# A change to a kernel

A Trainium2 kernel in Tile for eight cores. Each change is traced through the code before it is run; then its result is given, and at the end why.

## The inputs

From the reference program:

~~~python
kernel_name = 'mk_prb_d2_jaxref_r8_2739e7'
~~~

The reference program's inputs, by name, type and shape, before any split over the cores:

~~~text
L0_attn_hidden_states: bfloat16 [4, 512, 256]
L0_attn_w_qkv: bfloat16 [768, 256]
L0_attn_b_qkv: bfloat16 [768]
L0_attn_w_out: bfloat16 [256, 256]
L0_attn_b_out: bfloat16 [256]
L0_ffn_gate_weight: bfloat16 [16, 256]
L0_ffn_w_gate: bfloat16 [16, 256, 176]
L0_ffn_w_up: bfloat16 [16, 256, 176]
L0_ffn_w_down: bfloat16 [16, 176, 256]
L0_ffn_ws_gate: bfloat16 [256, 352]
L0_ffn_ws_up: bfloat16 [256, 352]
L0_ffn_ws_down: bfloat16 [352, 256]
L1_attn_w_qkv: bfloat16 [384, 256]
L1_attn_b_qkv: bfloat16 [384]
L1_attn_w_out: bfloat16 [256, 256]
L1_attn_b_out: bfloat16 [256]
L1_ffn_W1: bfloat16 [7, 256, 256]
L1_ffn_Wg: bfloat16 [7, 256, 256]
L1_ffn_W2: bfloat16 [7, 256, 256]
L1_ffn_Ws1: bfloat16 [256, 256]
L1_ffn_Wsg: bfloat16 [256, 256]
L1_ffn_Ws2: bfloat16 [256, 256]
L1_ffn_gate_w: bfloat16 [256, 7]
L1_ffn_gate_b: bfloat16 [7]
L1_ffn_biases: bfloat16 [7]
~~~

## The kernel

This version passes the check below. Parts that the changes do not touch are left out, as marked.

~~~python
from contextlib import ExitStack
import concourse.bass as bass
from concourse import mybir
from concourse.libnrt import (
    PhysicalAddress,
    get_dma_mask_from_physical,
    logical_to_physical_core_id,
)
F32 = mybir.dt.float32
BF16 = mybir.dt.bfloat16
U8 = mybir.dt.uint8
I32 = mybir.dt.int32
F16 = mybir.dt.float16
ALU = mybir.AluOpType
ACTF = mybir.ActivationFunctionType
AX = mybir.AxisListType
ET = mybir.EngineType
GROUPS = [list(range(8))]
EPS = 1e-5
OFF = 72.0
DEN_MAX = 1.0e34
def input_shard_spec():
    return {"L0_attn_hidden_states": (("core_a", "core_b"), None, None)}
def _route(arm, rank):
    phys = logical_to_physical_core_id(arm.logical - arm.logical % 8 + rank)
    pa = PhysicalAddress.from_phys(phys)
    return pa, get_dma_mask_from_physical(arm.pa.phys, phys)
def kernel(tc, ins, outs):
    with ExitStack() as es:
        _build(tc, ins, outs, es)
def _build(tc, ins, outs, es):
    nc = tc.nc
    cst = es.enter_context(tc.sbuf_pool(name="cst", bufs=1))
    wk = es.enter_context(tc.sbuf_pool(name="wk", bufs=2))
    ps = es.enter_context(tc.psum_pool(name="ps", bufs=1))
    es.enter_context(tc.manual_schedule(engines={ET.PE, ET.DVE, ET.Activation}))
    def st(shape, dt, name):
        return cst.tile(shape, dt, name=name, tag=name)
    def psum_t(shape, dt=F32):
        return ps.tile(shape, dt, name="pt", tag="t", bufs=1)
    def psum_m(shape, dt=F32):
        return ps.tile(shape, dt, name="pm", tag="m", bufs=1)
    def psum_a(shape, dt=F32):
        return ps.tile(shape, dt, name="pa", tag="acc", bufs=1)
    def psum_b(shape, dt=F32):
        return ps.tile(shape, dt, name="pb", tag="accb", bufs=1)
    def psum_s(shape, dt=F32):
        return ps.tile(shape, dt, name="pss", tag="s", bufs=2)
    mm = nc.tensor.matmul
    peer = st([128, 2, 2, 128], F16, "peer")
    gat = st([128, 2, 7, 256], BF16, "gat")
    cc = es.enter_context(tc.collective(replica_groups=GROUPS, shared_outs=[peer[:], gat[:]], sems=4))
    recv0, recv1, rva, rvb = cc.sems
    dr = es.enter_context(tc.tile_pool(name="dr", bufs=1, space=bass.MemoryType.DRAM))
    V, S, G, T = nc.vector, nc.scalar, nc.gpsimd, nc.tensor
# ... lines 56 to 64 left out
    S.dma_start(out=wq0[:], in_=ins["L0_attn_w_qkv"].rearrange("(c p) h -> p c h", p=128))
    b0row = st([128, 128], BF16, "b0row")
    V.memset(b0row[:], 0.0)
    S.dma_start(out=b0row[0:6, :], in_=ins["L0_attn_b_qkv"].rearrange("(c p) -> c p", p=128))
# ... lines 69 to 85 left out
    for i in range(4):
        e0, e1 = eb[i : i + 2]
        for dst, name in ((wg, "L0_ffn_w_gate"), (wu, "L0_ffn_w_up")):
# ... lines 89 to 93 left out
        if i == 0:
# ... lines 95 to 97 left out
            nc.sync.dma_start(out=wsd[0:96, 2, :], in_=ins["L0_ffn_ws_down"][256:352, :])
        c0, c1 = cb[i : i + 2]
        nc.sync.dma_start(out=wd[:, c0:c1, :], in_=wd_v[:, c0:c1, :])
        if i == 1:
            w1q = st([128, 3, 256], BF16, "w1q")
# ... lines 103 to 106 left out
    nc.sync.dma_start(out=gw1[:], in_=ins["L1_ffn_gate_w"].rearrange("(k p) e -> p k e", p=128))
    brow = st([128, 4, 32], BF16, "brow")
    bo1 = st([128, 256], BF16, "bo1")
    bv1 = st([128, 64], BF16, "bv1")
    gb1 = st([128, 7], BF16, "gb1")
    bs1 = st([128, 7], BF16, "bs1")
    V.memset(brow[:], 0.0)
    b1 = ins["L1_attn_b_qkv"][:]
    for a in range(2):
        nc.sync.dma_start(
            out=brow[4 * a : 4 * a + 4, :, 0:8],
            in_=b1[128 * a : 128 * a + 128].rearrange("(r j d) -> j r d", r=4, j=4),
        )
    nc.sync.dma_start(out=brow[8:10, :, 0:8], in_=b1[256:320].rearrange("(a r d) -> a r d", a=2, r=4))
    nc.sync.dma_start(out=gb1[:], in_=ins["L1_ffn_gate_b"][:].partition_broadcast(128))
    nc.sync.dma_start(out=bs1[:], in_=ins["L1_ffn_biases"][:].partition_broadcast(128))
    nc.sync.dma_start(out=bv1[:], in_=b1[320:384].partition_broadcast(128))
    W1 = st([128, 8, 2, 256], BF16, "W1")
    Wg = st([128, 8, 2, 256], BF16, "Wg")
    W2 = st([128, 8, 2, 256], BF16, "W2")
    for dst, name in ((W1, "L1_ffn_Ws1"), (Wg, "L1_ffn_Wsg"), (W2, "L1_ffn_Ws2")):
        nc.sync.dma_start(out=dst[:, 7, :, :], in_=ins[name].rearrange("(k p) f -> p k f", p=128))
    for dst, name in ((W1, "L1_ffn_W1"), (Wg, "L1_ffn_Wg"), (W2, "L1_ffn_W2")):
        nc.sync.dma_start(out=dst[:, 0:7, :, :], in_=ins[name].rearrange("e (k p) f -> p e k f", p=128))
    nc.sync.dma_start(out=bo1[:], in_=ins["L1_attn_b_out"][:].partition_broadcast(128))
    id32 = st([128, 128], F32, "id32")
    id16 = st([128, 128], F16, "id16")
    idb = st([128, 128], BF16, "idb")
    idm = st([128, 128], BF16, "idm")
    def ident(t, v):
        G.memset(t[:], 0.0)
        G.affine_select(
            out=t[:], in_=t[:], compare_op=ALU.not_equal, fill=v, base=0, pattern=[[-1, 128]], channel_multiplier=1
        )
    ident(id16, 1.0)
    ident(idb, 1.0)
    ident(id32, 1.0)
    nhalf = st([128, 2], F32, "nhalf")
    V.memset(nhalf[:], -0.5)
    ve = [st([128, 2], F32, f"ve{i}") for i in range(2)]
    col8 = st([128, 1], F32, "col8")
# ... lines 148 to 154 left out
    bd = st([128, 4, 32], BF16, "bd")
    def bn(src, t, stt, i):
        V.bn_stats(stt[:, i, :], src[:, t, :])
    def rstd(i, c=slice(0, 2)):
        V.tensor_scalar(ve[i][:, c], mv[i][:, c, 1], EPS, None, ALU.add)
        G.tensor_tensor(rs[i][:, c], ve[i][:, c], nhalf[:, c], ALU.pow)
    def norm_to(dst, src, mv, rs, t, i):
        V.tensor_scalar(dst[:, t, :], src[:, t, :], mv[:, i, 0:1], rs[:, i : i + 1], ALU.subtract, ALU.mult)
    xn = st([128, 4, 256], F16, "xn")
# ... lines 164 to 166 left out
    A = st([128, 2, 256], F16, "A")
# ... lines 168 to 205 left out
    for lo, hi in ((0, 768), (768, 1792), (1792, 2816)):
        v = sel[:, lo:hi]
        G.memset(v, 1.0)
        G.affine_select(
            out=v, in_=v, compare_op=ALU.is_ge, fill=0.0, base=lo, pattern=[[1, hi - lo]], channel_multiplier=-176
        )
        G.affine_select(
            out=v, in_=v, compare_op=ALU.is_ge, fill=0.0, base=175 - lo, pattern=[[-1, hi - lo]],
            channel_multiplier=176,
        )
# ... lines 216 to 220 left out
    ident(idm, 1.0 / 64)
    mpad = [st([128, 4, 128], BF16, f"mpad{i}") for i in range(2)]
    for t in mpad:
        G.memset(t[:], 0.0)
    wqp = st([128, 2, 8, 128], BF16, "wqp")
    G.memset(wqp[:], 0.0)
    wkp = st([128, 2, 2, 128], BF16, "wkp")
    G.memset(wkp[:], 0.0)
    vp = st([128, 4, 8, 9], BF16, "vp")
    G.memset(vp[:], 1.0)
    kM = st([128, 2, 4, 512], F16, "kM")
    ksM = st([128, 2, 4, 128], F16, "ksM")
    def x_transposes(hv):
        pt = psum_t([128, 2, 2, 128], F16)
        for t in range(2):
            for k in range(2):
                T.transpose(pt[:, k, t, :], xn[:, 2 * hv + t, 128 * k : 128 * k + 128], id16[:])
        V.tensor_copy(xnT[:, :, 256 * hv : 256 * hv + 256], pt[:].rearrange("p k t c -> p k (t c)"))
    def transpose2(dst, src, psum, cp):
        pt = psum([128, 2, 2, 128], BF16)
        for oc in range(2):
            for k in range(2):
                T.transpose(pt[:, k, oc, :], src[:, oc, 128 * k : 128 * k + 128], idb[:])
        cp(dst[:], pt[:].rearrange("p k o c -> p k (o c)"))
    x_transposes(0)
    pkb = psum_b([128, 2])
    for h2 in range(2):
        for o in range(2):
            mm(pkb[:, h2 : h2 + 1], wq0[:, 2 + o, 128 * h2 : 128 * h2 + 128], b0c[:, o : o + 1], start=o == 0, stop=o == 1)
    V.tensor_scalar(kb[:], pkb[:], 1.0 / 16, None, ALU.mult)
    ptm = psum_m([128, 2, 256])
    for h2 in range(2):
        for h1 in range(2):
# ... lines 254 to 259 left out
    def gate_w():
        pt = psum_t([128, 2, 128])
        for qt in range(2):
            mm(pt[:, qt, :], Wz[:, qt, :], id16[:], start=True, stop=True)
        V.tensor_copy(WT0[:], pt[:].rearrange("p q c -> p (q c)"))
    def m0_mm():
        pm_ = psum_t([128, 2, 256])
        for h1 in range(2):
            for o in range(2):
                mm(pm_[:, h1, :], wq0[:, 4 + o, 128 * h1 : 128 * h1 + 128], woT[:, o, :], start=o == 0, stop=o == 1)
        S.copy(M0[:], pm_[:])
    def rb_mm():
        pb = psum_t([128, 256])
        for o in range(2):
            mm(pb[:], b0c[:, 4 + o : 5 + o].to_broadcast([128, 128]), woT[:, o, :], start=o == 0, stop=o == 1)
        V.tensor_tensor(rb0[:], pb[:], bo0[:], ALU.add)
        for t in range(2):
            G.tensor_tensor(xr[:, t, :], xa[:, t, :], rb0[:], ALU.add)
    PT0 = st([128, 4, 256], F16, "PT0")
    ctxT0 = st([128, 2, 256], F16, "ctxT0")
    def pt_trans(qt):
        pt = psum_t([128, 4, 128], F16)
        for kt in range(4):
            T.transpose(pt[:, kt, :], P0[:, qt, 128 * kt : 128 * kt + 128], id16[:])
        S.copy(PT0[:, :, 128 * qt : 128 * qt + 128], pt[:])
    def ctx_mm():
        pt = psum_t([128, 2, 256])
        for h in range(2):
            for kt in range(4):
                mm(pt[:, h, :], xn[:, kt, 128 * h : 128 * h + 128], PT0[:, kt, :], start=kt == 0, stop=kt == 3)
        S.copy(ctxT0[:], pt[:])
    def up_mm(s, wgate, wup, cols, rhs, tok):
        for which, w in ((0, wgate), (1, wup)):
            for ci, (c, n) in enumerate(cols):
                for k in range(2):
                    mm(s[0:n, which, ci, tok], w(k, c, n), rhs(k), start=k == 0, stop=k == 1)
# ... lines 296 to 300 left out
    def acc_of(qt):
        if acc0[qt] is None:
            acc0[qt] = ps.tile([128, 256], F32, name=f"acc0{qt}", tag=("acc", "accb")[qt], bufs=1)
        return acc0[qt]
    def att_out():
        for qt in range(2):
            for h in range(2):
                mm(acc_of(qt)[:], ctxT0[:, h, 128 * qt : 128 * qt + 128], M0[:, h, :],
                   start=not st0[qt], stop=False, skip_group_check=True)
                st0[qt] = True
    def up0(i):
# ... lines 312 to 321 left out
        if i < 2:
            sl = wk.tile([128, 2, 256], F32, name="sl2", tag="e1th", bufs=2)
            S.activation(sl[0:n, 0:nn, :], s[0:n, 0, 0:nn, :], ACTF.Tanh, scale=0.5)
        else:
            sl = wk.tile([128, 2, 256], F16, name="sl", tag="e0sl", bufs=3)
            S.activation(sl[0:n, 0:nn, :], s[0:n, 0, 0:nn, :], ACTF.Silu)
        pairs[i] = (s, sl, n, nn)
    def t0(i):
        s, sl, n, nn = pairs[i]
        t = wk.tile([128, 2, 256], F16, name="tt", tag="e0tt", bufs=5)
        if i < 2:
            w = wk.tile([128, 2, 256], F32, name="w2", tag="e1w", bufs=2)
# ... lines 334 to 340 left out
        else:
            V.tensor_tensor(t[:], s[:, 1, :, :], sl[:], ALU.mult)
        pairs[i] = t
    def wb0(i):
        wb = psum_m([128, 2, 256])
        for ci in range(2):
            c = 256 * (i - 2) + 128 * ci
            mm(wb[:, ci, :], sel[:, c : c + 128], WT0[:], start=True, stop=True)
        a = wk.tile([128, 2, 256], F16, name="aa", tag="e0aa", bufs=11)
        V.tensor_tensor(a[:], wb[:], pairs[i][:], ALU.mult)
        pairs[i] = a
    def down0(i, qt, last=False):
        if i == 0:
            ch = [(wsd[:, 0, :], 128), (wsd[:, 1, :], 128)]
        elif i == 1:
            ch = [(wsd[0:96, 2, :], 96)]
        else:
            ch = [(wd[:, 2 * i - 4, :], 128), (wd[:, 2 * i - 3, :], 128)]
        for ci, (w, n) in enumerate(ch):
            mm(acc_of(qt)[:], pairs[i][0:n, ci, 128 * qt : 128 * qt + 128], w,
               start=not st0[qt], stop=last and ci == len(ch) - 1, skip_group_check=True)
            st0[qt] = True
    wv1 = st([128, 2, 64], BF16, "wv1")
    bq1 = st([128, 8], F32, "bq1")
    bk1 = st([128, 2], F32, "bk1")
    w1oT = st([128, 2, 256], BF16, "w1oT")
    ones1 = st([128, 1], BF16, "ones1")
    V.memset(ones1[:], 1.0)
    gw1f = st([128, 2, 7], F32, "gw1f")
    def prep_q():
        pt = psum_t([128, 2, 3, 128], BF16)
        for k in range(2):
            for oc in range(3):
                T.transpose(pt[:, k, oc, :], w1q[:, oc, 128 * k : 128 * k + 128], idb[:])
        for k in range(2):
            for a in range(2):
                S.copy(
                    wqp[:, k, 4 * a : 4 * a + 4, :].rearrange("p j (r e) -> p j r e", r=4)[:, :, :, 0:8],
                    pt[:, k, a, :].rearrange("p (r j d) -> p j r d", r=4, j=4),
                )
            S.copy(
                wkp[:, k, :, :].rearrange("p a (r e) -> p a r e", r=4)[:, :, :, 0:8],
                pt[:, k, 2, 0:64].rearrange("p (a r d) -> p a r d", a=2, r=4),
            )
        S.copy(wv1[:], pt[:, :, 2, 64:128])
    def prep_b():
        pt = psum_t([128, 10])
        mm(pt[:], brow[:].rearrange("p r e -> p (r e)"), idb[:, 0:10], start=True, stop=True)
        V.tensor_copy(bq1[:], pt[:, 0:8])
        V.scalar_tensor_tensor(bk1[:], col8[:].to_broadcast([128, 2]), 64.0, pt[:, 8:10], ALU.mult, ALU.add)
        V.tensor_copy(gw1f[:], gw1[:])
        V.tensor_scalar(offc[:], col8[:], -OFF * 8.0 ** 0.5 / 64, None, ALU.mult)
    def prep_bd():
        pt = psum_t([128, 128])
        mm(pt[:], ones8[:], bdsel[:].rearrange("p r e -> p (r e)"), start=True, stop=True)
        V.tensor_copy(bd[:].rearrange("p r e -> p (r e)"), pt[:])
    up0(0)
    up0(1)
    t0(0)
    pg = psum_t([128, 2, 16], BF16)
    for k in range(2):
        T.transpose(pg[:, k, :], gw0[:, 128 * k : 128 * k + 128], idb[0:16, 0:16])
    V.tensor_copy(gT0[:], pg[:])
    p32 = psum_m([128, 2, 2, 128], F32)
    for t in range(2):
        for k in range(2):
            T.transpose(p32[:, k, t, :], xn32[:, t, 128 * k : 128 * k + 128], id32[:])
    S.copy(xnT32[:], p32[:].rearrange("p k t c -> p k (t c)"))
    P0 = st([128, 2, 512], F16, "P0")
    nm0 = st([128, 2], F32, "nm0")
    sm0 = st([128, 2], F32, "sm0")
    psc = [psum_b([128, 512]), psum_t([128, 512])]
    for qt in range(2):
        for k in range(2):
            mm(psc[qt][:], tmpT[:, k, 128 * qt : 128 * qt + 128], xnT[:, k, :], start=k == 0, stop=k == 1)
    t0(1)
    for qt in range(2):
# ... lines 418 to 420 left out
    for qt in range(2):
# ... lines 422 to 431 left out
    for qt in range(2):
        V.max(mx0[:, qt, :], lg0[:, qt, :])
    V.tensor_scalar(ng0[:], mx0[:, :, 0], -1.0, None, ALU.mult)
    for qt in range(2):
# ... lines 436 to 438 left out
    for qt in range(2):
        V.tensor_scalar(P0[:, qt, :], P0[:, qt, :], sm0[:, qt : qt + 1], None, ALU.mult)
    V.reciprocal(sg0[:], sg0[:])
    for qt in range(2):
        V.scalar_tensor_tensor(Wt0[:, qt, :], lg0[:, qt, :], mx0[:, qt, 3:4], ex0[:, qt, :], ALU.is_ge, ALU.mult)
        V.tensor_scalar(Wz[:, qt, 0:16], Wt0[:, qt, :], sg0[:, qt : qt + 1], None, ALU.mult)
    NP = 13
    HOLD = 6
# ... lines 447 to 481 left out
    for i in range(HOLD, HOLD + 2):
        down0(i, 1)
    down0(NP - 1, 0, last=True)
    x1 = st([128, 2, 256], F32, "x1")
    y32 = st([128, 2, 256], F32, "y32")
    yT32 = st([128, 2, 2, 128], F32, "yT32")
    yT = st([128, 2, 2, 128], F16, "yT")
    qT = st([128, 2, 4, 256], F16, "qT")
    kT = st([128, 2, 512], F16, "kT")
    SC = 8.0 ** -0.5
    post = {}
    turn = [0]
    tail = []
    def nb(shape, dt=F32):
        turn[0] = (turn[0] + 1) % 3
        if tail and turn[0] == 2:
            turn[0] = 0
        return (psum_m, psum_b, psum_t)[turn[0]](shape, dt)
    def x1_stats(t):
        V.tensor_tensor(x1[:, t, :], acc0[t][:], xr[:, t, :], ALU.add)
        bn(x1, t, stt[0], t)
        V.bn_aggr(mv[0][:, t, :], stt[0][:, t, :])
        rstd(0, slice(t, t + 1))
    def y_norm(t):
        V.tensor_scalar(y32[:, t, :], x1[:, t, :], mv[0][:, t, 0:1], rs[0][:, t : t + 1], ALU.subtract, ALU.mult)
        G.tensor_tensor(x1[:, t, :], x1[:, t, :], bo1[:], ALU.add)
    def y_trans(t, cp):
        pt = psum_m([128, 2, 128], F32)
        for k in range(2):
            T.transpose(pt[:, k, :], y32[:, t, 128 * k : 128 * k + 128], id32[:])
        cp(yT[:, t, :, :], pt[:])
        S.copy(yT32[:, t, :, :], pt[:])
    def send(t, dst, sem):
        for arm in tc.SwitchCoreId([ET.Pool], n=128):
            pa_, mask = _route(arm, (arm.logical % 8) ^ 1)
            cc.remote_dma(dst, yT[:, t, :, :], remote_sem=sem, pid=pa_.pnc, routing_id=pa_.rid, dma_engine_mask=mask)
    def q_proj(t, a, psum, eng):
        pq = psum([128, 4, 128])
        for j in range(4):
            for k in range(2):
                mm(pq[:, j, :], wqp[:, k, 4 * a + j, :], yT[:, t, k, :], start=k == 0, stop=k == 1)
        dst = qT[:, a, :, 128 * t : 128 * t + 128]
        if eng is V:
            V.tensor_tensor(dst, pq[:], bq1[:, 4 * a : 4 * a + 4].unsqueeze(2).to_broadcast([128, 4, 128]), ALU.add)
        else:
            for j in range(4):
                S.activation(dst[:, j, :], pq[:, j, :], ACTF.Identity, bias=bq1[:, 4 * a + j : 4 * a + j + 1])
    sq = st([128, 2, 512], BF16, "sq")
    nw = st([128, 2, 128], F32, "nw")
    mk = st([128, 2, 128], U8, "mk")
    ks = st([128, 2, 128], F16, "ks")
    bdm = bd[:].rearrange("p r e -> p (r e)")
    def blk(b):
        return slice(128 * b, 128 * b + 128)
    def k_mm(src, t, b, psum, eng):
        p = psum([128, 2, 128])
        for a in range(2):
            for k in range(2):
                mm(p[:, a, :], wkp[:, k, a, :], src[:, t, k, :], start=k == 0, stop=k == 1)
        for a in range(2):
            S.activation(sq[:, a, blk(b)], p[:, a, :], ACTF.Square, bias=bk1[:, a : a + 1])
        if eng is V:
            V.tensor_tensor(kT[:, :, blk(b)], p[:], bk1[:].unsqueeze(2).to_broadcast([128, 2, 128]), ALU.add)
        else:
            for a in range(2):
                S.activation(kT[:, a, blk(b)], p[:, a, :], ACTF.Identity, bias=bk1[:, a : a + 1])
    def challenge(b, psum):
        pn = psum([128, 2, 128])
        for a in range(2):
            mm(pn[:, a, :], bdm, sq[:, a, blk(b)], start=True, stop=True)
        if b == 0:
            S.copy(nw[:], pn[:])
            S.copy(ks[:], kT[:, :, blk(0)])
            return
        V.tensor_tensor(mk[:], pn[:], nw[:], ALU.is_ge)
        V.copy_predicated(ks[:], mk[:], kT[:, :, blk(b)])
        if b < 3:
            V.tensor_tensor(nw[:], pn[:], nw[:], ALU.max)
    def v_proj(src, hv, psum):
        p = psum([128, 2, 64])
        for t in range(2):
            for k in range(2):
                mm(p[:, t, :], src[:, t, k, :], wv1[:, k, :], start=k == 0, stop=k == 1)
        V.tensor_tensor(
            vp[:, 2 * hv : 2 * hv + 2, :, 0:8], p[:].rearrange("p t (g d) -> p t g d", g=8),
            bv1[:].rearrange("p (g d) -> p g d", g=8).unsqueeze(1).to_broadcast([128, 2, 8, 8]), ALU.add,
        )
    lg1 = st([128, 2, 7], F32, "lg1")
# ... lines 570 to 578 left out
    lgp = []
    def gate1_mm(qt, psum):
        if qt == 0:
            lgp.append(psum([128, 2, 8]))
        for k in range(2):
            mm(lgp[0][:, qt, 0:7], yT32[:, qt, k, :], gw1f[:, k, :], start=k == 0, stop=k == 1)
    def gate1_lg():
        V.tensor_tensor(lg1[:], lgp[0][:, :, 0:7], gb1[:].unsqueeze(1).to_broadcast([128, 2, 7]), ALU.add)
        V.tensor_reduce(ng1[:], lg1[:], AX.X, ALU.max, negate=True)
    def gate1_exp():
        for qt in range(2):
            S.activation(ex1[:, qt, :], lg1[:, qt, :], ACTF.Exp, bias=ng1[:, qt : qt + 1], accum_out=s1[:, qt : qt + 1])
    def gate1_b():
        V.reciprocal(s1[:], s1[:])
        for qt in range(2):
            V.tensor_scalar(pr1[:, qt, :], ex1[:, qt, :], s1[:, qt : qt + 1], None, ALU.mult)
        V.tensor_tensor(bp1[:, :, 0:7], pr1[:], bs1[:].unsqueeze(1).to_broadcast([128, 2, 7]), ALU.add)
    def gate1_c():
        for qt in range(2):
            V.max(mx1[:, qt, :], bp1[:, qt, :])
        for qt in range(2):
            V.scalar_tensor_tensor(
                Wt1[:, qt, :], bp1[:, qt, 0:7], mx1[:, qt, 2:3], pr1[:, qt, :], ALU.is_ge, ALU.mult,
                accum_out=w1s[:, qt : qt + 1],
            )
    def gate1_d():
        V.reciprocal(w1s[:], w1s[:])
        for qt in range(2):
            V.tensor_scalar(Wz1[:, qt, 0:7], Wt1[:, qt, :], w1s[:, qt : qt + 1], 0.5, ALU.mult, ALU.mult)
# ... lines 608 to 610 left out
    def tt_of(e):
        if e not in tt1:
            tt1[e] = wk.tile([128, 2, 256], BF16, name="tt1", tag="e0aa", bufs=11)
        return tt1[e]
# ... lines 615 to 617 left out
    def up1_mm(e, toks):
        if e not in ups:
            ups[e] = psum_s([128, 2, 2, 256])
        for t in toks:
            up_mm(
                ups[e], lambda k, c, n: W1[:, e, k, c : c + n], lambda k, c, n: Wg[:, e, k, c : c + n],
                [(0, 128), (128, 128)], (lambda k: yT[:, :, k, :]) if t is None else (lambda k: yT[:, t, k, :]),
                slice(0, 256) if t is None else slice(128 * t, 128 * t + 128),
            )
    def act1(e):
        s = ups[e]
        sl = wk.tile([128, 2, 256], BF16, name="sl7", tag="sl7", bufs=2)
        up = wk.tile([128, 2, 256], BF16, name="up7", tag="up7", bufs=2)
        S.activation(sl[:], s[:, 0, :, :], ACTF.Silu)
        S.activation(up[:], s[:, 1, :, :], ACTF.Copy, scale=1.0 if e == 7 else 2.0)
        G.tensor_tensor(tt_of(e)[:], sl[:], up[:], ALU.mult)
    def half1(n, e, ci):
        s = nb([128, 2, 256])
        for which, wt in ((0, W1), (1, Wg)):
            for k in range(2):
                mm(s[:, which, :], wt[:, e, k, 128 * ci : 128 * ci + 128], yT[:, :, k, :], start=k == 0, stop=k == 1)
        def rest():
            th = wk.tile([128, 256], F32, name="thh", tag="e1thh", bufs=2)
            w = wk.tile([128, 256], F32, name="wh", tag="e1wh", bufs=2)
            S.activation(th[:], s[:, 0, :], ACTF.Tanh, scale=0.5)
            V.scalar_tensor_tensor(w[:], th[:], 1.0, s[:, 0, :], ALU.add, ALU.mult)
            V.tensor_tensor(tt_of(e)[:, ci, :], s[:, 1, :], w[:], ALU.mult)
            if ci == 1:
                ready(e)
        post.setdefault(n + 1, []).append(rest)
    def wb1(psum):
        pt = psum([128, 2, 128])
        for qt in range(2):
            mm(pt[:, qt, :], Wz1[:, qt, :], idb[:], start=True, stop=True)
        V.tensor_copy(WT1[:], pt[0:8, :, :].rearrange("p q c -> p (q c)"))
        ups["w"] = True
        wdr = dr.tile([8, 256], BF16, name="wdr")
        nc.sync.dma_start(out=wdr[:], in_=WT1[:])
        nc.sync.dma_start(
            out=WB1[:].rearrange("p e t -> p (e t)"),
            in_=wdr[0:7, :].rearrange("e t -> (e t)").partition_broadcast(128),
        )
    a1s = {}
    held = []
    def ready(e):
        held.append(e)
        if "w" in ups:
            for x in held:
                mul1(x)
            held.clear()
    def mul1(e):
        if e < 7:
            G.tensor_tensor(tt1[e][:], tt1[e][:], WB1[:, e, :].unsqueeze(1).to_broadcast([128, 2, 256]), ALU.mult)
        a1s[e] = tt1[e][:]
    def down1(e, last=False):
        if accs[0] is None:
            accs[0] = ps.tile([128, 2, 256], F32, name="acc1", tag="acc", bufs=1)
        for ci in range(2):
            for qt in range(2):
                mm(accs[0][:, qt, :], a1s[e][:, ci, 128 * qt : 128 * qt + 128], W2[:, e, ci, :],
                   start=not started[0], stop=last and ci == 1 and qt == 1, skip_group_check=True)
                started[0] = True
    units = [(0, 0), (0, 1), (1, 0), (1, 1)]
    PTs = {}
    sps = {}
    avs = {}
    ctx1 = st([128, 2, 256], F16, "ctx1")
    ctxT = st([128, 2, 2, 128], F16, "ctxT")
    rcs = st([128, 8, 2, 4], F32, "rcs")
    rm = st([128, 2], F32, "rm")
    xo = st([128, 2, 256], BF16, "xo")
    def max_first(r, psum):
        p = psum([128, 4, 128])
        for j in range(4):
            mm(p[:, j, :], qT[32 * r : 32 * r + 32, 0, j, 0:128], ks[32 * r : 32 * r + 32, 0, :], start=True, stop=True)
        V.tensor_reduce(mpad[0][:, :, 32 * r + 8], p[:], AX.X, ALU.max, negate=True)
    def max_part(u, j):
        qt, a = units[u]
        p = nb([128, 4, 128])
        mm(p[:], qT[:, a, j, 128 * qt : 128 * qt + 128], ksM[:, a, :, :], start=True, stop=True)
        V.tensor_reduce(mpad[u % 2][:, j, 8::32], p[:], AX.X, ALU.max, negate=True)
    def mask_k(hv, rs_):
        for r in rs_:
            pr = slice(32 * r, 32 * r + 32)
            G.tensor_copy(kM[pr, :, r, 256 * hv : 256 * hv + 256], kT[pr, :, 256 * hv : 256 * hv + 256])
    def mask_ks():
        for r in range(4):
            pr = slice(32 * r, 32 * r + 32)
            G.tensor_copy(ksM[pr, :, r, :], ks[pr, :, :])
    def shift_add(u, pr, off, psum=nb):
        qt, a = units[u]
        pt = psum([128, 4, 128])
        for j in range(4):
            mm(pt[:, j, :], mpad[u % 2][:, j, :], idm[:], start=True, stop=True)
        qv = qT[pr, a, :, 128 * qt : 128 * qt + 128]
        if off:
            V.scalar_tensor_tensor(qv, pt[pr], offc[pr, 0:1], qv, ALU.add, ALU.add)
        else:
            V.tensor_tensor(qv, pt[pr], qv, ALU.add)
    def st_mm(n):
        st_, kt = divmod(n, 4)
        u, rp = divmod(st_, 2)
        qt, a = units[u]
        if kt == 0:
            PTs[st_] = wk.tile([128, 4, 2, 4, 128], BF16, name="PT", tag="PT", bufs=2)
        p = psum_s([128, 2, 512])
        for ri in range(2):
            r = 2 * rp + ri
            pr = slice(32 * r, 32 * r + 32) if u == 0 else slice(0, 128)
            km = kT[pr, a, blk(kt)] if u == 0 else kM[:, a, r, blk(kt)]
            mm(p[:, ri, :], km, qT[pr, a, :, 128 * qt : 128 * qt + 128], start=True, stop=True)
        sps[n] = p
    def exp(n):
        S.activation(
            PTs[n // 4][:, n % 4, :, :, :], sps.pop(n)[:].rearrange("p r (j q) -> p r j q", j=4), ACTF.Exp, scale=SC
        )
    def av(s, ri):
        u, rp = divmod(s, 2)
        a = units[u][1]
        if ri == 0:
            avs[s] = nb([128, 2, 4, 9])
        for j in range(4):
            for kt in range(4):
                mm(avs[s][:, ri, j, :], PTs[s][:, kt, ri, j, :], vp[:, kt, 4 * a + 2 * rp + ri, :],
                   start=kt == 0, stop=kt == 3)
    def av_kt(s, kt, psum):
        u, rp = divmod(s, 2)
        a = units[u][1]
        if kt == 0:
            avs[s] = psum([128, 2, 4, 9])
        for ri in range(2):
            for j in range(4):
                mm(avs[s][:, ri, j, :], PTs[s][:, kt, ri, j, :], vp[:, kt, 4 * a + 2 * rp + ri, :],
                   start=kt == 0 and ri == 0 and j == 0, stop=kt == 3, skip_group_check=True)
    def av_fin(s):
        u, rp = divmod(s, 2)
        qt, a = units[u]
        pt = avs.pop(s)
        rc = rcs[:, s, :, :]
        V.reciprocal(rc, pt[:, :, :, 8])
        g0 = 4 * a + 2 * rp
        dst = ctx1[:, qt, 32 * g0 : 32 * g0 + 64].rearrange("p (r j d) -> p r j d", r=2, j=4)
        V.tensor_tensor(dst, pt[:, :, :, 0:8], rc.unsqueeze(3).to_broadcast([128, 2, 4, 8]), ALU.mult)
    def warm(n):
        p = ps.tile([128, 512], F32, name="wrm", tag="acc", bufs=1)
        for i in range(n):
            mm(p[:], idb[:], W1[:, 7, :, :], start=True, stop=True)
    def moe_add():
        for qt in range(2):
            V.tensor_tensor(x1[:, qt, :], accs[0][:, qt, :], x1[:, qt, :], ALU.add)
    po = {}
    def out_t(qt):
        pt = nb([128, 2, 128], F16)
        for k in range(2):
            T.transpose(pt[:, k, :], ctx1[:, qt, 128 * k : 128 * k + 128], id16[:])
        V.tensor_copy(ctxT[:, qt, :, :], pt[:])
    def out_mm(qt):
        po[qt] = nb([128, 256])
        for k in range(2):
            mm(po[qt][:], ctxT[:, qt, k, :], w1oT[:, k, :], start=k == 0, stop=k == 1)
    def out_add(qt):
        V.tensor_tensor(xo[:, qt, :], po.pop(qt)[:], x1[:, qt, :], ALU.add)
    x1_stats(0)
    for i in range(HOLD + 2, NP):
        down0(i, 1, last=i == NP - 1)
    y_norm(0)
    y_trans(0, S.copy)
    send(0, peer[:, 0, :, :], recv0)
    x1_stats(1)
    k_mm(yT, 0, 0, psum_b, S)
    challenge(0, psum_t)
    warm(1)
    y_norm(1)
    y_trans(1, V.tensor_copy)
    send(1, peer[:, 1, :, :], recv1)
    cc.wait_inc(recv0, 16, acquire=[peer[:, 0, :, :]])
    cc.wait_inc(recv1, 16, acquire=[peer[:, 1, :, :]])
    k_mm(yT, 1, 1, psum_b, S)
    k_mm(peer, 0, 2, psum_t, S)
    challenge(1, psum_m)
    up1_mm(7, [None])
    challenge(2, psum_b)
    k_mm(peer, 1, 3, psum_m, V)
    q_proj(0, 0, psum_a, S)
    act1(7)
    challenge(3, psum_t)
    up1_mm(0, [None])
    act1(0)
    S.preload_act_table(ACTF.Exp)
    mask_ks()
    max_first(0, psum_m)
    max_first(1, psum_b)
    warm(3)
    shift_add(0, slice(0, 64), True, psum_t)
    q_proj(0, 1, psum_m, S)
    gate1_mm(0, psum_b)
    gate1_mm(1, None)
    warm(1)
    gate1_lg()
    mul1(7)
    allp = slice(0, 128)
    fill = {
        0: [lambda n: max_first(2, nb), lambda n: max_first(3, nb), lambda n: v_proj(yT, 0, nb), lambda n: warm(2)],
        1: [lambda n: shift_add(0, slice(64, 128), True), lambda n: v_proj(peer, 1, nb), lambda n: warm(2),
            lambda n: gate1_exp()],
        2: [lambda n: max_part(1, 0), lambda n: warm(2), lambda n: mask_k(0, range(4)), lambda n: mask_k(1, range(4))],
        3: [lambda n: max_part(1, 1), lambda n: q_proj(1, 0, nb, V)],
        4: [lambda n: max_part(1, 2), lambda n: down1(7)],
        5: [lambda n: max_part(1, 3)],
        6: [lambda n: shift_add(1, allp, True), lambda n: q_proj(1, 1, nb, V)],
        7: [lambda n: half1(n, 1, 0)],
        8: [lambda n: gate1_b(), lambda n: half1(n, 1, 1)],
        9: [lambda n: max_part(2, 0), lambda n: gate1_c()],
        10: [lambda n: max_part(2, 1), lambda n: gate1_d(), lambda n: half1(n, 2, 0)],
        11: [lambda n: wb1(nb), lambda n: ready(0)],
        12: [lambda n: max_part(2, 2), lambda n: half1(n, 2, 1)],
        13: [lambda n: max_part(2, 3)],
        14: [lambda n: shift_add(2, allp, True), lambda n: half1(n, 3, 0)],
        15: [lambda n: half1(n, 3, 1)],
        16: [lambda n: max_part(3, 0), lambda n: down1(0)],
        17: [lambda n: half1(n, 4, 0)],
        18: [lambda n: max_part(3, 1), lambda n: down1(1)],
        19: [lambda n: half1(n, 4, 1)],
        20: [lambda n: max_part(3, 2), lambda n: half1(n, 5, 0)],
        21: [lambda n: max_part(3, 3), lambda n: down1(2)],
        22: [lambda n: shift_add(3, allp, True), lambda n: half1(n, 5, 1)],
        23: [lambda n: half1(n, 6, 0)],
        24: [lambda n: half1(n, 6, 1), lambda n: down1(3)],
        25: [lambda n: out_t(0), lambda n: down1(4)],
        26: [lambda n: down1(5)],
        27: [lambda n: out_mm(0)],
        28: [lambda n: down1(6, last=True), lambda n: moe_add(), lambda n: out_add(0)],
    }
    st_mm(0)
    for n in range(32):
        exp(n)
        if n < 31:
            st_mm(n + 1)
        for f in post.get(n, []):
            f()
        if n == 28:
            tail.append(1)
        if n in (28, 29):
            av(6, n - 28)
            if n == 29:
                av_fin(6)
        elif 4 <= n < 28 and n % 4 in (1, 2):
            av(n // 4 - 1, n % 4 - 1)
            if n % 4 == 2:
                av_fin(n // 4 - 1)
        for f in fill.get(n, []):
            f(n)
        if n >= 29:
            av_kt(7, n - 29, psum_t)
        if n == 31:
            V.tensor_reduce(rm[:, 0:1], rcs[:, 0:7, :, :].rearrange("p s r j -> p (s r j)"), AX.X, ALU.min)
    av_kt(7, 3, None)
    av_fin(7)
    out_t(1)
    f01 = st([128, 2], BF16, "f01")
    fi = st([1, 1], I32, "fi")
    V.tensor_reduce(rm[:, 1:2], rcs[:, 7, :, :].rearrange("p r j -> p (r j)"), AX.X, ALU.min)
    V.tensor_scalar(f01[:], rm[:], 1.0 / DEN_MAX, None, ALU.is_lt)
    pf = nb([1, 2])
    mm(pf[:], ones1[:], f01[:], start=True, stop=True)
    out_mm(1)
    with nc.allow_low_precision("counts of at most 256"):
        V.tensor_reduce(fi[:], pf[:], AX.X, ALU.add)
    out_add(1)
    bad = nc.values_load(
        fi[:], engines=(ET.PE, ET.DVE, ET.Activation, ET.Pool, ET.SP), min_val=0, max_val=256
    )
    with tc.If(bad > 0, preferred_fallthrough_block=False):
        for u in range(4):
            qt, a = units[u]
# ... lines 893 to 932 left out
~~~

## The check

Each version is built for the chip and then run in the instruction-level simulator with its race detector on. The run must end, and the outputs must be finite and agree with the reference within bounds. A version can fail by a data race, a semaphore race, a deadlock, NaN or inf, wrong values, a read of memory that it has not written, or a refusal by the build. The simulator fills memory that was never written with NaN and refuses most reads of bytes that still belong to an earlier tile. Tile gives a tile its slot at its first write; tiles of one tag take their slots in the order in which the code first writes them, while other ready work may be reordered; a deadlock over slots is found when the kernel is built.

## Change 1, to the kernel above

~~~diff
--- before.py
+++ after.py
@@ -118,6 +118,7 @@
             in_=b1[128 * a : 128 * a + 128].rearrange("(r j d) -> j r d", r=4, j=4),
         )
     nc.sync.dma_start(out=brow[8:10, :, 0:8], in_=b1[256:320].rearrange("(a r d) -> a r d", a=2, r=4))
+    c89 = st([128, 1], F32, "c89")
     nc.sync.dma_start(out=gb1[:], in_=ins["L1_ffn_gate_b"][:].partition_broadcast(128))
     nc.sync.dma_start(out=bs1[:], in_=ins["L1_ffn_biases"][:].partition_broadcast(128))
     nc.sync.dma_start(out=bv1[:], in_=b1[320:384].partition_broadcast(128))
@@ -229,7 +230,7 @@
     vp = st([128, 4, 8, 9], BF16, "vp")
     G.memset(vp[:], 1.0)
     kM = st([128, 2, 4, 512], F16, "kM")
-    ksM = st([128, 2, 4, 128], F16, "ksM")
+    ksM = st([128, 2, 4, 64], F16, "ksM")
     def x_transposes(hv):
         pt = psum_t([128, 2, 2, 128], F16)
         for t in range(2):
@@ -361,8 +362,6 @@
                start=not st0[qt], stop=last and ci == len(ch) - 1, skip_group_check=True)
             st0[qt] = True
     wv1 = st([128, 2, 64], BF16, "wv1")
-    bq1 = st([128, 8], F32, "bq1")
-    bk1 = st([128, 2], F32, "bk1")
     w1oT = st([128, 2, 256], BF16, "w1oT")
     ones1 = st([128, 1], BF16, "ones1")
     V.memset(ones1[:], 1.0)
@@ -384,10 +383,8 @@
             )
         S.copy(wv1[:], pt[:, :, 2, 64:128])
     def prep_b():
-        pt = psum_t([128, 10])
-        mm(pt[:], brow[:].rearrange("p r e -> p (r e)"), idb[:, 0:10], start=True, stop=True)
-        V.tensor_copy(bq1[:], pt[:, 0:8])
-        V.scalar_tensor_tensor(bk1[:], col8[:].to_broadcast([128, 2]), 64.0, pt[:, 8:10], ALU.mult, ALU.add)
+        V.tensor_reduce(c89[:], id32[:, 8:10], AX.X, ALU.add)
+        V.tensor_scalar(brow[:, :, 8], c89[:].to_broadcast([128, 4]), 64.0, None, ALU.mult)
         V.tensor_copy(gw1f[:], gw1[:])
         V.tensor_scalar(offc[:], col8[:], -OFF * 8.0 ** 0.5 / 64, None, ALU.mult)
     def prep_bd():
@@ -497,35 +494,41 @@
         if tail and turn[0] == 2:
             turn[0] = 0
         return (psum_m, psum_b, psum_t)[turn[0]](shape, dt)
-    def x1_stats(t):
+    def x1_bn(t):
         V.tensor_tensor(x1[:, t, :], acc0[t][:], xr[:, t, :], ALU.add)
         bn(x1, t, stt[0], t)
+    def x1_rstd(t):
         V.bn_aggr(mv[0][:, t, :], stt[0][:, t, :])
         rstd(0, slice(t, t + 1))
     def y_norm(t):
         V.tensor_scalar(y32[:, t, :], x1[:, t, :], mv[0][:, t, 0:1], rs[0][:, t : t + 1], ALU.subtract, ALU.mult)
+    def x1_bias(t):
         G.tensor_tensor(x1[:, t, :], x1[:, t, :], bo1[:], ALU.add)
     def y_trans(t, cp):
         pt = psum_m([128, 2, 128], F32)
         for k in range(2):
             T.transpose(pt[:, k, :], y32[:, t, 128 * k : 128 * k + 128], id32[:])
         cp(yT[:, t, :, :], pt[:])
-        S.copy(yT32[:, t, :, :], pt[:])
+        return lambda: S.copy(yT32[:, t, :, :], pt[:])
     def send(t, dst, sem):
         for arm in tc.SwitchCoreId([ET.Pool], n=128):
             pa_, mask = _route(arm, (arm.logical % 8) ^ 1)
             cc.remote_dma(dst, yT[:, t, :, :], remote_sem=sem, pid=pa_.pnc, routing_id=pa_.rid, dma_engine_mask=mask)
+    browm = brow[:].rearrange("p r e -> p (r e)")
+    def bias_mm(p, c, n):
+        mm(p[:], browm, idb[:, c : c + n].unsqueeze(2).to_broadcast([128, n, 128]),
+           start=True, stop=False, skip_group_check=True)
     def q_proj(t, a, psum, eng):
         pq = psum([128, 4, 128])
+        bias_mm(pq, 4 * a, 4)
         for j in range(4):
             for k in range(2):
-                mm(pq[:, j, :], wqp[:, k, 4 * a + j, :], yT[:, t, k, :], start=k == 0, stop=k == 1)
+                mm(pq[:, j, :], wqp[:, k, 4 * a + j, :], yT[:, t, k, :], start=False, stop=k == 1, skip_group_check=True)
         dst = qT[:, a, :, 128 * t : 128 * t + 128]
         if eng is V:
-            V.tensor_tensor(dst, pq[:], bq1[:, 4 * a : 4 * a + 4].unsqueeze(2).to_broadcast([128, 4, 128]), ALU.add)
+            V.tensor_copy(dst, pq[:])
         else:
-            for j in range(4):
-                S.activation(dst[:, j, :], pq[:, j, :], ACTF.Identity, bias=bq1[:, 4 * a + j : 4 * a + j + 1])
+            S.copy(dst, pq[:])
     sq = st([128, 2, 512], BF16, "sq")
     nw = st([128, 2, 128], F32, "nw")
     mk = st([128, 2, 128], U8, "mk")
@@ -535,28 +538,33 @@
         return slice(128 * b, 128 * b + 128)
     def k_mm(src, t, b, psum, eng):
         p = psum([128, 2, 128])
+        bias_mm(p, 8, 2)
         for a in range(2):
             for k in range(2):
-                mm(p[:, a, :], wkp[:, k, a, :], src[:, t, k, :], start=k == 0, stop=k == 1)
-        for a in range(2):
-            S.activation(sq[:, a, blk(b)], p[:, a, :], ACTF.Square, bias=bk1[:, a : a + 1])
+                mm(p[:, a, :], wkp[:, k, a, :], src[:, t, k, :], start=False, stop=k == 1, skip_group_check=True)
+        S.activation(sq[:, :, blk(b)], p[:], ACTF.Square)
         if eng is V:
-            V.tensor_tensor(kT[:, :, blk(b)], p[:], bk1[:].unsqueeze(2).to_broadcast([128, 2, 128]), ALU.add)
+            V.tensor_copy(kT[:, :, blk(b)], p[:])
         else:
-            for a in range(2):
-                S.activation(kT[:, a, blk(b)], p[:, a, :], ACTF.Identity, bias=bk1[:, a : a + 1])
+            S.copy(kT[:, :, blk(b)], p[:])
     def challenge(b, psum):
         pn = psum([128, 2, 128])
         for a in range(2):
             mm(pn[:, a, :], bdm, sq[:, a, blk(b)], start=True, stop=True)
         if b == 0:
-            S.copy(nw[:], pn[:])
-            S.copy(ks[:], kT[:, :, blk(0)])
-            return
-        V.tensor_tensor(mk[:], pn[:], nw[:], ALU.is_ge)
-        V.copy_predicated(ks[:], mk[:], kT[:, :, blk(b)])
-        if b < 3:
-            V.tensor_tensor(nw[:], pn[:], nw[:], ALU.max)
+            V.tensor_copy(nw[:], pn[:])
+            V.tensor_copy(ks[:], kT[:, :, blk(0)])
+        elif b < 3:
+            beat(pn[:], kT[:, :, blk(b)], 128, True)
+        else:
+            for h in range(2):
+                c = slice(384 + 64 * h, 448 + 64 * h)
+                beat(pn[:, :, 64 * h : 64 * h + 64], kT[:, :, c], 64, h == 0)
+    def beat(norm, keys, n, keep):
+        V.tensor_tensor(mk[:, :, 0:n], norm, nw[:, :, 0:n], ALU.is_ge)
+        V.copy_predicated(ks[:, :, 0:n], mk[:, :, 0:n], keys)
+        if keep:
+            V.tensor_tensor(nw[:, :, 0:n], norm, nw[:, :, 0:n], ALU.max)
     def v_proj(src, hv, psum):
         p = psum([128, 2, 64])
         for t in range(2):
@@ -636,15 +644,15 @@
         for which, wt in ((0, W1), (1, Wg)):
             for k in range(2):
                 mm(s[:, which, :], wt[:, e, k, 128 * ci : 128 * ci + 128], yT[:, :, k, :], start=k == 0, stop=k == 1)
+        th = wk.tile([128, 256], F32, name="thh", tag="e1thh", bufs=2)
+        S.activation(th[:], s[:, 0, :], ACTF.Tanh, scale=0.5)
         def rest():
-            th = wk.tile([128, 256], F32, name="thh", tag="e1thh", bufs=2)
             w = wk.tile([128, 256], F32, name="wh", tag="e1wh", bufs=2)
-            S.activation(th[:], s[:, 0, :], ACTF.Tanh, scale=0.5)
             V.scalar_tensor_tensor(w[:], th[:], 1.0, s[:, 0, :], ALU.add, ALU.mult)
             V.tensor_tensor(tt_of(e)[:, ci, :], s[:, 1, :], w[:], ALU.mult)
             if ci == 1:
                 ready(e)
-        post.setdefault(n + 1, []).append(rest)
+        post.setdefault(n, []).append(rest)
     def wb1(psum):
         pt = psum([128, 2, 128])
         for qt in range(2):
@@ -669,10 +677,10 @@
         if e < 7:
             G.tensor_tensor(tt1[e][:], tt1[e][:], WB1[:, e, :].unsqueeze(1).to_broadcast([128, 2, 256]), ALU.mult)
         a1s[e] = tt1[e][:]
-    def down1(e, last=False):
+    def down1(e, last=False, cis=(0, 1)):
         if accs[0] is None:
             accs[0] = ps.tile([128, 2, 256], F32, name="acc1", tag="acc", bufs=1)
-        for ci in range(2):
+        for ci in cis:
             for qt in range(2):
                 mm(accs[0][:, qt, :], a1s[e][:, ci, 128 * qt : 128 * qt + 128], W2[:, e, ci, :],
                    start=not started[0], stop=last and ci == 1 and qt == 1, skip_group_check=True)
@@ -687,15 +695,16 @@
     rm = st([128, 2], F32, "rm")
     xo = st([128, 2, 256], BF16, "xo")
     def max_first(r, psum):
-        p = psum([128, 4, 128])
+        p = psum([128, 4, 64])
         for j in range(4):
-            mm(p[:, j, :], qT[32 * r : 32 * r + 32, 0, j, 0:128], ks[32 * r : 32 * r + 32, 0, :], start=True, stop=True)
+            mm(p[:, j, :], qT[32 * r : 32 * r + 32, 0, j, 0:128], ks[32 * r : 32 * r + 32, 0, 0:64], start=True, stop=True)
         V.tensor_reduce(mpad[0][:, :, 32 * r + 8], p[:], AX.X, ALU.max, negate=True)
-    def max_part(u, j):
+    def max_part(u, jp):
         qt, a = units[u]
-        p = nb([128, 4, 128])
-        mm(p[:], qT[:, a, j, 128 * qt : 128 * qt + 128], ksM[:, a, :, :], start=True, stop=True)
-        V.tensor_reduce(mpad[u % 2][:, j, 8::32], p[:], AX.X, ALU.max, negate=True)
+        p = nb([128, 2, 4, 64])
+        for ji in range(2):
+            mm(p[:, ji, :, :], qT[:, a, 2 * jp + ji, 128 * qt : 128 * qt + 128], ksM[:, a, :, :], start=True, stop=True)
+        V.tensor_reduce(mpad[u % 2][:, 2 * jp : 2 * jp + 2, 8::32], p[:], AX.X, ALU.max, negate=True)
     def mask_k(hv, rs_):
         for r in rs_:
             pr = slice(32 * r, 32 * r + 32)
@@ -703,7 +712,7 @@
     def mask_ks():
         for r in range(4):
             pr = slice(32 * r, 32 * r + 32)
-            G.tensor_copy(ksM[pr, :, r, :], ks[pr, :, :])
+            G.tensor_copy(ksM[pr, :, r, :], ks[pr, :, 0:64])
     def shift_add(u, pr, off, psum=nb):
         qt, a = units[u]
         pt = psum([128, 4, 128])
@@ -735,7 +744,7 @@
         u, rp = divmod(s, 2)
         a = units[u][1]
         if ri == 0:
-            avs[s] = nb([128, 2, 4, 9])
+            avs[s] = psum_t([128, 2, 4, 9])
         for j in range(4):
             for kt in range(4):
                 mm(avs[s][:, ri, j, :], PTs[s][:, kt, ri, j, :], vp[:, kt, 4 * a + 2 * rp + ri, :],
@@ -777,84 +786,93 @@
             mm(po[qt][:], ctxT[:, qt, k, :], w1oT[:, k, :], start=k == 0, stop=k == 1)
     def out_add(qt):
         V.tensor_tensor(xo[:, qt, :], po.pop(qt)[:], x1[:, qt, :], ALU.add)
-    x1_stats(0)
+    x1_bn(0)
+    x1_rstd(0)
     for i in range(HOLD + 2, NP):
         down0(i, 1, last=i == NP - 1)
+    x1_bn(1)
     y_norm(0)
-    y_trans(0, S.copy)
+    x1_rstd(1)
+    warm(5)
+    c0 = y_trans(0, S.copy)
     send(0, peer[:, 0, :, :], recv0)
-    x1_stats(1)
+    c0()
+    y_norm(1)
+    warm(1)
     k_mm(yT, 0, 0, psum_b, S)
+    c1 = y_trans(1, V.tensor_copy)
+    send(1, peer[:, 1, :, :], recv1)
     challenge(0, psum_t)
-    warm(1)
-    y_norm(1)
-    y_trans(1, V.tensor_copy)
-    send(1, peer[:, 1, :, :], recv1)
+    c1()
+    k_mm(yT, 1, 1, psum_b, S)
     cc.wait_inc(recv0, 16, acquire=[peer[:, 0, :, :]])
     cc.wait_inc(recv1, 16, acquire=[peer[:, 1, :, :]])
-    k_mm(yT, 1, 1, psum_b, S)
-    k_mm(peer, 0, 2, psum_t, S)
-    challenge(1, psum_m)
+    for t in range(2):
+        x1_bias(t)
+    q_proj(0, 0, psum_m, S)
+    challenge(1, psum_t)
     up1_mm(7, [None])
-    challenge(2, psum_b)
-    k_mm(peer, 1, 3, psum_m, V)
-    q_proj(0, 0, psum_a, S)
+    gate1_mm(0, psum_a)
+    gate1_mm(1, None)
+    gate1_lg()
+    k_mm(peer, 0, 2, psum_b, S)
+    challenge(2, psum_m)
+    beat(nw[:, :, 64:128], ks[:, :, 64:128], 64, True)
+    k_mm(peer, 1, 3, psum_t, V)
+    challenge(3, psum_b)
     act1(7)
-    challenge(3, psum_t)
     up1_mm(0, [None])
     act1(0)
     S.preload_act_table(ACTF.Exp)
+    gate1_exp()
     mask_ks()
     max_first(0, psum_m)
-    max_first(1, psum_b)
-    warm(3)
-    shift_add(0, slice(0, 64), True, psum_t)
+    max_first(1, psum_t)
+    warm(2)
+    shift_add(0, slice(0, 64), True, psum_b)
     q_proj(0, 1, psum_m, S)
-    gate1_mm(0, psum_b)
-    gate1_mm(1, None)
-    warm(1)
-    gate1_lg()
+    turn[0] = 0
     mul1(7)
     allp = slice(0, 128)
+    halves = {
+        4: (1, 0), 7: (1, 1), 8: (2, 0), 11: (2, 1), 12: (3, 0), 15: (3, 1), 16: (4, 0), 19: (4, 1),
+        20: (5, 0), 22: (5, 1), 23: (6, 0), 24: (6, 1),
+    }
     fill = {
-        0: [lambda n: max_first(2, nb), lambda n: max_first(3, nb), lambda n: v_proj(yT, 0, nb), lambda n: warm(2)],
-        1: [lambda n: shift_add(0, slice(64, 128), True), lambda n: v_proj(peer, 1, nb), lambda n: warm(2),
-            lambda n: gate1_exp()],
-        2: [lambda n: max_part(1, 0), lambda n: warm(2), lambda n: mask_k(0, range(4)), lambda n: mask_k(1, range(4))],
-        3: [lambda n: max_part(1, 1), lambda n: q_proj(1, 0, nb, V)],
-        4: [lambda n: max_part(1, 2), lambda n: down1(7)],
-        5: [lambda n: max_part(1, 3)],
-        6: [lambda n: shift_add(1, allp, True), lambda n: q_proj(1, 1, nb, V)],
-        7: [lambda n: half1(n, 1, 0)],
-        8: [lambda n: gate1_b(), lambda n: half1(n, 1, 1)],
-        9: [lambda n: max_part(2, 0), lambda n: gate1_c()],
-        10: [lambda n: max_part(2, 1), lambda n: gate1_d(), lambda n: half1(n, 2, 0)],
-        11: [lambda n: wb1(nb), lambda n: ready(0)],
-        12: [lambda n: max_part(2, 2), lambda n: half1(n, 2, 1)],
-        13: [lambda n: max_part(2, 3)],
-        14: [lambda n: shift_add(2, allp, True), lambda n: half1(n, 3, 0)],
-        15: [lambda n: half1(n, 3, 1)],
-        16: [lambda n: max_part(3, 0), lambda n: down1(0)],
-        17: [lambda n: half1(n, 4, 0)],
-        18: [lambda n: max_part(3, 1), lambda n: down1(1)],
-        19: [lambda n: half1(n, 4, 1)],
-        20: [lambda n: max_part(3, 2), lambda n: half1(n, 5, 0)],
-        21: [lambda n: max_part(3, 3), lambda n: down1(2)],
-        22: [lambda n: shift_add(3, allp, True), lambda n: half1(n, 5, 1)],
-        23: [lambda n: half1(n, 6, 0)],
-        24: [lambda n: half1(n, 6, 1), lambda n: down1(3)],
-        25: [lambda n: out_t(0), lambda n: down1(4)],
-        26: [lambda n: down1(5)],
-        27: [lambda n: out_mm(0)],
-        28: [lambda n: down1(6, last=True), lambda n: moe_add(), lambda n: out_add(0)],
+        0: [lambda: gate1_b(), lambda: max_first(2, nb), lambda: max_first(3, nb), lambda: v_proj(yT, 0, nb),
+            lambda: gate1_c(), lambda: warm(1)],
+        1: [lambda: shift_add(0, slice(64, 128), True), lambda: v_proj(peer, 1, nb), lambda: gate1_d(),
+            lambda: mask_k(0, range(4)), lambda: mask_k(1, range(4)), lambda: warm(1)],
+        2: [lambda: max_part(1, 0), lambda: wb1(nb), lambda: down1(7)],
+        3: [lambda: max_part(1, 1)],
+        4: [],
+        5: [lambda: shift_add(1, allp, True)],
+        6: [lambda: q_proj(1, 0, nb, V)],
+        9: [lambda: max_part(2, 0)],
+        10: [lambda: max_part(2, 1), lambda: ready(0)],
+        13: [lambda: shift_add(2, allp, True)],
+        14: [lambda: q_proj(1, 1, nb, V)],
+        15: [lambda: down1(0, cis=(0,))],
+        16: [lambda: down1(0, cis=(1,))],
+        17: [lambda: max_part(3, 0)],
+        18: [lambda: max_part(3, 1)],
+        19: [lambda: down1(1, cis=(0,))],
+        20: [lambda: down1(1, cis=(1,))],
+        21: [lambda: shift_add(3, allp, True), lambda: down1(2, cis=(0,))],
+        23: [lambda: down1(2, cis=(1,))],
+        24: [lambda: down1(3, cis=(0,))],
+        25: [lambda: down1(3, cis=(1,)), lambda: out_t(0)],
+        26: [lambda: down1(4)],
+        27: [lambda: out_mm(0), lambda: down1(5)],
+        28: [lambda: down1(6, last=True), lambda: moe_add(), lambda: out_add(0)],
     }
     st_mm(0)
     for n in range(32):
         exp(n)
         if n < 31:
             st_mm(n + 1)
-        for f in post.get(n, []):
-            f()
+        if n in halves:
+            half1(n, *halves[n])
         if n == 28:
             tail.append(1)
         if n in (28, 29):
@@ -865,8 +883,8 @@
             av(n // 4 - 1, n % 4 - 1)
             if n % 4 == 2:
                 av_fin(n // 4 - 1)
-        for f in fill.get(n, []):
-            f(n)
+        for f in fill.get(n, []) + post.get(n, []):
+            f()
         if n >= 29:
             av_kt(7, n - 29, psum_t)
         if n == 31:
~~~

### Trace

1. The diff, hunk by hunk.
 - `c89` [128,1] F32 is added in pool `cst`.
 - `ksM` shrinks from 128 to 64 columns.
 - `bq1` and `bk1` go. `prep_b` drops its `psum_t` tile and matmul, and writes `c89` and `brow[:, :, 8]`.
 - `x1_stats` splits into `x1_bn` and `x1_rstd`. The `bo1` add becomes `x1_bias`. `y_trans` returns its second copy as a lambda.
 - `bias_mm` opens the accumulation in `q_proj` and `k_mm`. The evacuations become plain copies.
 - `challenge` uses `beat`, and the last block is taken in two halves of 64.
 - `half1` runs Tanh at once and queues `rest` for the same `n`.
 - `down1` takes `cis`. `max_first` reads 64 keys, and `max_part` does two j at a time.
 - `av` takes `psum_t` in place of `nb`.
 - The order before the loop, `halves`, `fill` and the place of `post` change. `turn[0] = 0` is set.

2. Bias through PE. Does `brow` give what `bk1` gave? `bias_mm` has stationary `browm` and moving `idb[:, c : c + n]` repeated 128 times, so column block i of `p` receives `brow[c+i, m]` in partition m. That is the old `pt[:, c+i]`. For the 64 at m = 32r+8, `c89` sums columns 8 and 9 of `id32`, so it is 1 on partitions 8 and 9. `brow[8:10, r, 8]` then becomes 64, exact in BF16, on the rows that `bias_mm(p, 8, 2)` selects. The DMAs write only columns 0:8, so column 8 is otherwise the memset zero. The construction of `col8` is left out, but its use in the old `bk1` and the layout `32 * r + 8` of `mpad` agree with this.

3. Accumulation flags. `bias_mm` is `start=True` and covers all of `p[:]`: 4×128 fp32 = 2 KiB for q, 1 KiB for k. The later matmuls have `start=False`. The Trainium skill's page on PSUM says such a write adds wherever the bit is set, and the bias matmul set every column used. One opening per bank, then only additions: the sums are right. Both operands of the bias matmul are BF16. The stride-0 repeat is on a free dim of the moving operand.

4. Champions. `beat` is defined after `challenge` but first called later, so the name exists. Blocks 0 to 2 compete over 128 columns. Then `beat(nw[:, :, 64:128], ks[:, :, 64:128], 64, True)` folds the upper half into the lower. Block 3 comes as columns 384:448 and 448:512, and `nw` is kept after the first. `ks[:, :, 0:64]` is complete before `mask_ks` and `max_first`, which read exactly 64 columns. The result is only a softmax shift; a smaller maximum is cancelled by the denominator column of `vp`, within the overflow test.

5. Order before the loop. `x1_bn(0)` reads the "acc" tile before `warm(5)` reuses the tag. `x1_bn(1)` reads "accb" before `k_mm(yT, 0, 0, psum_b, S)`. `c0()` reads the first `y_trans` tile before the second `y_trans` takes "m". `c1()` precedes `q_proj(0, 0, psum_m, S)`. `gate1_mm` needs both halves of `yT32`, and both copies come earlier. `x1_bias` follows both `y_norm` calls, so the norm still reads unbiased `x1`. These close.

6. The units in the loop. `max_part(1, ...)` runs at n = 2 and 3, `shift_add(1)` at 5, and `st_mm(8)`, the first of unit 1, is issued at n = 7. Unit 2: `q_proj(1, 0)` at 6, maxima at 9 and 10, shift at 13, `st_mm(16)` at 15. Unit 3: 14, then 17 and 18, 21, and `st_mm(24)` at 23. Every operand is ready in program order.

7. Slots. Can `nb` hand out `psum_t` while `av` holds it? Tag "t" has `bufs=1`. For s = 0 to 5, `avs[s] = psum_t([128, 2, 4, 9])` is first written at n%4 == 1, written again by `av(s, 1)` at n%4 == 2, and read last by `av_fin(s)` in that second iteration. `nb` steps `turn` before picking: 1 is b, 2 is t, 0 is m. From `turn[0] = 0`:
 - n=0: `max_first(2)` b, `max_first(3)` t, `v_proj` m.
 - n=1: `shift_add` b, `v_proj` t.
 - n=2: `max_part(1, 0)` m, `wb1` b.
 - n=3: `max_part(1, 1)` t.
 - n=4: `half1(4, 1, 0)` m.
 - n=5: `av(0, 0)` opens t; `shift_add(1)` gets b, no clash.
 - n=6: `av(0, 1)`, `av_fin(0)`; then `q_proj(1, 0)` gets t, after the last reader.
 - n=7: `half1` m. n=8: `half1` b.
 - n=9: `av(1, 0)` opens t; then `max_part(2, 0)` steps 1 to 2 and gets t.

 The two tiles meet at n=9.

8. What follows at n=9? The new tile's first write is `mm(p[:, ji, :, :], ...)` in `max_part(2, 0)`. It needs the slot of `avs[1]`, which is free only after `V.reciprocal(rc, pt[:, :, :, 8])` and the `V.tensor_tensor` of `av_fin(1)` at n=10. Those need the matmuls of `av(1, 1)`, also at n=10. `tc.manual_schedule(engines={ET.PE, ET.DVE, ET.Activation})` names PE and DVE, so their written order is the one they run in. On PE the `max_part` matmul stands before `av(1, 1)`; on DVE its `tensor_reduce` stands before `av_fin(1)`. PE waits for a release that depends on a later PE instruction: a cycle. No other slot exists for the tag, and `tail` steers `nb` away from t only from n=28.

9. Could the count be off by one? Calls outside `nb` do not move `turn`: `st_mm` uses `psum_s`, `warm` and `down1` use tag "acc", and the gate steps inside the loop take no PSUM. `ready(0)` works in SBUF. The explicit reset fixes the start. The count stands.

10. Remaining places. Continuing: n=10 m, n=11 b, n=12 t (released by `rest` in that trip), n=13 m, n=14 b, n=15 t, n=16 m, n=17 b, n=18 t after `av_fin`, n=19 m, n=20 b. At n=21 `av(4, 0)` opens t and `shift_add(3)` gets t: a second cycle of the same form. At n=25 `out_t(0)` gets m, which is harmless. `half1` ends within its trip, and no fill of a trip with `halves` takes its tag before `rest`. `down1` halves follow the `ready` of their expert: expert 1 at n=7, expert 2 at n=11, expert 6 at n=24.

11. Weighing. The bias fold, the halved champions and the moved copies hold. The left-out fallback could still use removed names, but nothing printed shows it. The slot cycle at n=9 is certain given the fixed PE order and would be met while the kernel is built, with a repeat at n=21. The forecast is a deadlock over the single "t" slot.

Verdict before the run: it deadlocks (chance of passing: 4 in 100).

### Result

The version deadlocked.

~~~text
concourse.bass_interp.DeadlockException: Deadlock detected!
Tile pt_1421 (needed by I-1422, InstMatmult from kernel.py::706) is waiting for a slot of tag 't' of pool 'ps' (bufs=1); all of that tag's slots are held by pt_1404.
If the tiles on a line above must be live at the same time, raise bufs= for their tag or give some of them another tag.
Core 0, ins I-1423, InstMatmult from kernel.py::706 deadlocked waiting for instruction I-1422, InstMatmult from kernel.py::706 to start in instruction I-1423
Core 0, ins I-1424, InstTensorReduce from kernel.py::707 deadlocked waiting for instruction I-1422, InstMatmult from kernel.py::706 to complete in instruction I-1424
Core 0, ins I-1424, InstTensorReduce from kernel.py::707 deadlocked waiting for instruction I-1423, InstMatmult from kernel.py::706 to complete in instruction I-1424
Core 0, ins I-1427, InstMatmult from kernel.py::737 deadlocked waiting for instruction I-1423, InstMatmult from kernel.py::706 to start in instruction I-1427
Core 0, ins I-1428, InstMatmult from kernel.py::737 deadlocked waiting for instruction I-1427, InstMatmult from kernel.py::737 to start in instruction I-1428
Core 0, ins I-1429, InstMatmult from kernel.py::750 deadlocked waiting for instruction I-1428, InstMatmult from kernel.py::737 to start in instruction I-1429
Core 0, ins I-1430, InstMatmult from kernel.py::750 deadlocked waiting for instruction I-1429, InstMatmult from kernel.py::750 to start in instruction I-1430
Core 0, ins I-1431, InstMatmult from kernel.py::750 deadlocked waiting for instruction I-1430, InstMatmult from kernel.py::750 to start in instruction I-1431
Core 0, ins I-1433, InstMatmult from kernel.py::750 deadlocked waiting for instruction I-1432, InstMatmult from 
~~~

## Trying a fix

Steps 7, 8 and 10 found it: `pt_1421`, first written by I-1422 at line 706 in `max_part`, wants tag 't' while `pt_1404`, the `avs` tile, holds it. A repair can keep `nb` off 't' while `avs` is filled; one test there covers n=9 and n=21.

~~~diff
--- before.py
+++ after.py
@@ -492,5 +492,5 @@
     def nb(shape, dt=F32):
         turn[0] = (turn[0] + 1) % 3
-        if tail and turn[0] == 2:
+        if (tail or avs) and turn[0] == 2:
             turn[0] = 0
         return (psum_m, psum_b, psum_t)[turn[0]](shape, dt)
~~~

Between the first `av` and `av_fin`, `nb` now alternates m and b. Recounted, n=9 and n=17 get m, n=21 gets b, and the `half1` of n=22 gets m. The later `half1` calls get b and t, `out_t(0)` gets m and `out_mm(0)` b. Each tile is read out before its tag returns. The risk left is a numeric or build fault that the deadlock hid; the bias and champion arithmetic holds on reading. Chance of passing: 87 in 100.

The patched version passed the check.

The pass confirms that keeping `nb` off "t" while `avs` is filled removes the deadlock and leaves the outputs within bounds; the patched version was not run on a chip. The patch cures the fault for the check and keeps every line of change 1. It gives up one of three tags for `nb` while an accumulator is open.

## Why change 1 failed

The rule that decides the case comes from the build's message and the code's fixed order: a tag with `bufs=1` gives its slot to a new tile only after the last reader of the old one, and PE cannot pass a waiting matmul to reach those that this reader needs.

In the first kernel `av` also drew from `nb`. At most one further `nb` call came before `av_fin`, so the rotation gave a different tag.

On a chip. The build stops while the instructions are being ordered, so no program exists and nothing reaches a chip.

The trace in hindsight. The forecast was right. Steps 7 and 8 decided it, and the count that step 9 questioned and kept stands. Step 10's second cycle at n=21 also recounts correctly for the failing version, but was not run, since the first stops the build. The patched version lacks it: the skips at n=9 and n=17 shift the rotation, and `shift_add(3)` takes "b". The pass also bears out, for the simulator, steps 2 to 6, whose lines it keeps, though no run tested them one by one. Step 2 rested partly on the left-out construction of `col8`, and step 11 named the left-out fallback as unseen.

To carry over. When a tile held across loop trips shares a single-slot tag with a rotating allocator and the engines run in written order, count the rotation by hand and check that no call written between its first write and its last read lands on that tag.
